# A change to a kernel

A Trainium2 kernel in raw Bass. Each change is traced through the code before it is run; then its result is given, and at the end why.

## The inputs

The reference program's inputs, by name, type and shape:

~~~text
x: float32 [32, 128, 128]
ctx_1024: float32 [32, 128, 128]
mask_BxSxS2_ik1: int32 [32, 128, 128]
L0_attn_phazor_init_re: float32 [128]
L0_attn_phazor_init_im: float32 [128]
L0_attn_phazor_angle: float32 [128]
L0_attn_ln_minus_ln_phazor_abs: float32 [128]
L0_attn_last_conv_re: float32 [128]
L0_attn_last_conv_im: float32 [128]
L0_attn_ln_phazor_scale: float32 [128]
L0_xattn_Wq: float32 [128, 128]
L0_xattn_bq: float32 [128]
L0_xattn_Wk: float32 [128, 128]
L0_xattn_bk: float32 [128]
L0_xattn_Wv: float32 [128, 128]
L0_xattn_bv: float32 [128]
L0_xattn_Wo: float32 [128, 128]
L0_xattn_bo: float32 [128]
L0_ffn_w_gate: float32 [352, 128]
L0_ffn_w_up: float32 [352, 128]
L0_ffn_w_down: float32 [128, 352]
~~~

## The kernel

This version passes the check below. Parts that the changes do not touch are left out, as marked.

~~~python
from contextlib import ExitStack
import concourse.bass as bass
from concourse import mybir
F32 = mybir.dt.float32
BF16 = mybir.dt.bfloat16
I32 = mybir.dt.int32
U32 = mybir.dt.uint32
ALU = mybir.AluOpType
ACT = mybir.ActivationFunctionType
AX_X = mybir.AxisListType.X
P = 128
EPS = 1e-5
BLOCK = 16
TINY_SCALE = 1e-12
MASKED = -float(2 ** 60)
TIE_DOWN = 1.0 + 2.0 ** -22
TWO_PI = 6.283185307179586
TURN = 6.283185
ROUND = 1.5 * 2.0 ** 23
EXPONENT_BITS = 0x7F800000
GRID_MAGIC = 1.5 * 2.0 ** 22
Q_PARTS = (0, 0, 0, 1, 1, 2)
K_PARTS = (0, 1, 2, 0, 1, 0)
def positive(eng, sem, value):
    if isinstance(value, int) and value <= 0:
        return
    eng.wait_ge(sem, value)
def build_decoder(nc, x, ctx_in, mask_in, init_re, init_im, angle, ln_abs, last_re, last_im, ln_scale,
                  Wq, bq, Wk, bk, Wv, bv, Wo, bo, w_gate, w_up, w_down, out):
    B, S, D = x.shape
    H, DK = 16, 8
    G = 4
    NG = H // G
    F = w_gate.shape[0]
    FT = [(c, min(P, F - c)) for c in range(0, F, P)]
    NT = len(FT)
    NC = len(Q_PARTS)
    KROWS = NC * DK
    MROWS = 2
    TAPS = S + 2
    CH = 16
    NCH = D // CH
    WB = (2 * NT * P + F) // BLOCK
    SCALE = DK ** -0.5
    ANGLES = 11
    NORM_STAGES = 5
    STAGES = 9
    WFQ_AFTER = 5
    carry_at = [0]
    parts_dram = nc.dram_tensor("qk_parts", [2, 2, 3, P, S], BF16).ap()
    taps_dram = nc.dram_tensor("padded_taps", [D, 2 * S], F32).ap()
    with ExitStack() as stack:
        def sb(name, shape, dt=F32):
            return stack.enter_context(nc.sbuf_tensor(name, shape, dt))
        def sem(name):
            return stack.enter_context(nc.semaphore(name))
        bank = [stack.enter_context(nc.psum_tensor(f"bank{i}", [P, 512], F32)) for i in range(8)]
        X = sb("X", [P, B, D])
        XN1 = sb("XN1", [P, B, D])
        T = sb("T", [P, D, S])
# ... lines 61 to 74 left out
        MV = sb("MV", [P, B, 2])
        ROW_STAT = [sb(f"ROW_STAT{i}", [P, 4, 6]) for i in range(2)]
        ROW_MV = [sb(f"ROW_MV{i}", [P, 4, 2]) for i in range(2)]
        eps_row = sb("eps_row", [P, 2])
        neg_half = sb("neg_half", [P, B])
        IF = sb("IF", [P, P])
        IP = sb("IP", [P, P])
        zeros = sb("zeros", [P, S])
        FLIP = sb("FLIP", [P, P])
        IB = sb("IB", [P, P], BF16)
        W4 = sb("W4", [P, 4, D])
        WT = sb("WT", [P, 4, D])
        bqk = sb("bqk", [P, 2])
        bqk_dh = sb("bqk_dh", [P, 2])
        BV = sb("BV", [P, D])
        BO = sb("BO", [P, D])
        WF = sb("WF", [P, WB * BLOCK])
        WFQ = sb("WFQ", [P, WB * BLOCK])
        WGU = sb("WGU", [P, 2, F])
        WD = sb("WD", [P, NT, D])
        XN2 = [sb(f"XN2_{i}", [P, D]) for i in range(2)]
        CTX = [sb(f"CTX{i}", [P, D]) for i in range(2)]
        XCT = [sb(f"XCT{i}", [P, 2, S]) for i in range(2)]
        QF = [sb(f"QF{i}", [P, 2, S]) for i in range(2)]
        REST = sb("REST", [P, 2, S])
        PARTS = [sb(f"PARTS{i}", [P, 2, 3, S], BF16) for i in range(2)]
        QS = [sb(f"QS{i}", [P, H, S], BF16) for i in range(4)]
        KS = [sb(f"KS{i}", [P, H, S], BF16) for i in range(4)]
        VZ = [sb(f"VZ{i}", [P, NG, G, 64]) for i in range(4)]
        MI = [sb(f"MI{i}", [P, S], I32) for i in range(2)]
        MB = [sb(f"MB{i}", [P, S], BF16) for i in range(4)]
        NM = [sb(f"NM{i}", [P, H]) for i in range(2)]
        MS = [sb(f"MS{i}", [P, MROWS, H], BF16) for i in range(2)]
        MT = [sb(f"MT{i}", [MROWS * H, S], BF16) for i in range(2)]
        PT = [sb(f"PT{i}", [P, G * S]) for i in range(NG)]
        YC = PT[0:2]
        OT = [sb(f"OT{i}", [P, 2 * S]) for i in range(2)]
        RZ = sb("RZ", [P, H])
        ON = [sb(f"ON{i}", [P, D]) for i in range(2)]
        ONT = [sb(f"ONT{i}", [P, S]) for i in range(2)]
        NB = F // BLOCK
        NX = D // BLOCK
        freed = T[:].rearrange("p d s -> p (d s)")
        taken = [0]
        def again(width):
            taken[0] += width
            return freed[:, taken[0] - width:taken[0]]
        XN3 = [again(D) for i in range(2)]
        XQ = XN1
        XQ1 = [again(D) for i in range(2)]
        XQT = [again(S) for i in range(2)]
        SG = [again(F) for i in range(2)]
        UP = [again(F) for i in range(2)]
        HH = [again(F) for i in range(2)]
        HQ = [again(F) for i in range(2)]
        HQT = [again(NT * S).rearrange("p (j s) -> p j s", j=NT) for i in range(2)]
        OUT = [again(D) for i in range(2)]
        class Quantiser:
            def __init__(self, allocate, width, copies):
                blocks = width // BLOCK
                self.max = allocate(blocks)
                self.nudged = allocate(blocks)
                self.inv = allocate(blocks)
                self.norm = [allocate(width) for i in range(copies)]
                self.power = allocate(width)
                self.magic = allocate(width)
                self.sum = allocate(width)
                self.scale = [allocate(blocks) for i in range(2 * copies)]
                self.grid = [allocate(width) for i in range(copies)]
        q_w_scratch = sb("q_w_scratch", [P, 5 * (NT * P // BLOCK) + 5 * NT * P])
        w_taken = [0]
        def apart(width):
            w_taken[0] += width
            return q_w_scratch[:, w_taken[0] - width:w_taken[0]]
# ... lines 149 to 163 left out
        weights_ready = sem("weights_ready")
        wf_zeroed = sem("wf_zeroed")
        wfq_ready = sem("wfq_ready")
        xn1_ready = sem("xn1_ready")
        yc_ready = sem("yc_ready")
        conv_turned = sem("conv_turned")
        conv_done = sem("conv_done")
        conv_added = sem("conv_added")
        ctx_loaded = [sem(f"ctx_loaded{i}") for i in range(2)]
        mask_loaded = [sem(f"mask_loaded{i}") for i in range(2)]
        xn2_ready = sem("xn2_ready")
        bo_added = sem("bo_added")
        mb_ready = sem("mb_ready")
        xT_done = sem("xT_done")
        xct_ready = sem("xct_ready")
        proj_done = sem("proj_done")
        qf_ready = sem("qf_ready")
        v_ready = sem("v_ready")
        p1_ready = sem("p1_ready")
        rest_ready = sem("rest_ready")
        p2_ready = sem("p2_ready")
        p3_ready = sem("p3_ready")
        parts_out = [sem(f"parts_out{i}") for i in range(2)]
        qk_in = [sem(f"qk_in{i}") for i in range(4)]
        s_done = sem("s_done")
        max_done = sem("max_done")
        m1_ready = sem("m1_ready")
        m2_ready = sem("m2_ready")
        mT_done = sem("mT_done")
        mt_ready = sem("mt_ready")
        m_in = [sem(f"m_in{i}") for i in range(4)]
        st_done = sem("st_done")
        exp_done = sem("exp_done")
        pv_done = sem("pv_done")
        ot_ready = sem("ot_ready")
# ... lines 199 to 229 left out
        hT_done = sem("hT_done")
        hqt_ready = sem("hqt_ready")
        down_done = sem("down_done")
        out_ready = sem("out_ready")
        out_stored = [sem(f"out_stored{i}") for i in range(2)]
        def batch(i, k):
            return 4 * i + k
        def tile_of(i, k):
            return X[:, bass.ds(batch(i, k), 1), :].rearrange("p o d -> p (o d)")
        xT_ps = bank[4][:, 0:2 * S]
        mT_ps = bank[4][0:MROWS * H, 256:256 + S // 2].bitcast(BF16)
        q_ps, k_ps, v_ps = (bank[5][:, j * S:(j + 1) * S] for j in range(3))
        pv_ps = bank[6][:, 0:2 * S]
        oT_ps = bank[7][:, 0:2 * S]
        onT_ps = bank[7][:, 256:384]
        wo_ps = bank[7][:, 384:512]
        block = stack.enter_context(nc.Block())
        FIRST, LAST = -3, B + 2
        LOOP0, LOOPS = 3, 6
        REST0 = LOOP0 + 4 * LOOPS
        assert REST0 + 3 < B
        def attention(eng, step):
            for t in range(FIRST, LOOP0):
                step(0, t)
            with eng.Fori(0, LOOPS) as i:
                for u in range(4):
                    step(i, LOOP0 + u)
            for t in range(REST0, LAST + 1):
                step(0, t)
        def feed_forward(eng, step):
            for t in range(-4, 4):
                step(0, t)
            with eng.Fori(0, (B - 8) // 4) as i:
                for u in range(4):
                    step(i, 4 + u)
            for t in range(B - 4, B + 1):
                step(0, t)
        def there(i, k):
            return not isinstance(i, int) or 0 <= k < B
        @block.sync
        def _(sp):
# ... lines 271 to 288 left out
            def settled():
                sp.wait_ge(x_in, 16 * 4)
            def load_context(i, k):
                if not there(i, k):
                    return
                n = batch(i, k)
                positive(sp, xT_done, n - 1)
                settled()
                sp.dma_start(CTX[k % 2][:], ctx_in[bass.ds(n, 1)].rearrange("b s d -> (b s) d"))\
                    .then_inc(ctx_loaded[k % 2], 16)
            def load_mask(i, k):
                if not there(i, k):
                    return
                n = batch(i, k)
                positive(sp, mb_ready, n - 1)
                settled()
                sp.dma_start(MI[k % 2][:], mask_in[bass.ds(n, 1)].rearrange("b s d -> (b s) d"))\
                    .then_inc(mask_loaded[k % 2], 16)
            def spread(i, k):
                if not there(i, k):
                    return
                n = batch(i, k)
                sp.wait_ge(p3_ready, n + 1)
                settled()
                positive(sp, qk_in[(k - 2) % 4], 16 * 6 * (i + (k - 2) // 4 + 1))
                settled()
                sp.dma_start(parts_dram[k % 2].rearrange("a c p s -> p (a c) s"),
                             PARTS[k % 2][:].rearrange("p a c s -> p (a c) s"))\
                    .then_inc(parts_out[k % 2], 16)
            def gather(i, k):
                if not there(i, k):
                    return
                uses2 = 2 * i + k // 2
                positive(sp, st_done, NG * (batch(i, k) - 3))
                settled()
                sp.wait_ge(parts_out[k % 2], 16 * (uses2 + 1))
                base = (k % 2) * 6 * P * S
                for side, (dst, parts) in enumerate(((QS[k % 4], Q_PARTS), (KS[k % 4], K_PARTS))):
                    row = 0
                    while row < NC:
                        run = 1
                        rise = parts[row + 1] - parts[row] if row + 1 < NC else 0
                        if rise in (0, 1):
                            while row + run < NC and parts[row + run] - parts[row + run - 1] == rise:
                                run += 1
                        src = bass.AP(tensor=parts_dram.tensor,
                                      offset=base + (side * 3 + parts[row]) * P * S,
                                      ap=[[rise * P * S, run], [H * S, DK], [1, H * S]])
                        sp.dma_start(dst[row * DK:(row + run) * DK], src).then_inc(qk_in[k % 4], 16)
                        row += run
            def step(i, t):
                load_mask(i, t + 4)
                load_context(i, t + 5)
                spread(i, t + 3)
                gather(i, t + 3)
            load_context(0, 0)
            load_context(0, 1)
            load_mask(0, 0)
            attention(sp, step)
            def store(i, k):
                k -= 1
                if not there(i, k):
                    return
                n = batch(i, k)
                sp.wait_ge(out_ready, n + 1)
                settled()
                sp.dma_start(out[bass.ds(n, 1)].rearrange("b s d -> (b s) d"), OUT[k % 2])\
                    .then_inc(out_stored[k % 2], 16)
            feed_forward(sp, store)
            for slot in range(2):
                sp.wait_ge(out_stored[slot], 16 * (B // 2))
        @block.gpsimd
        def _(pool):
            pool.memset(IF[:], 0.0).then_inc(pool_ready, 1)
            pool.memset(zeros[:], 0.0).then_inc(pool_ready, 1)
# ... lines 364 to 391 left out
            for slot in range(4):
                pool.affine_select(out=KS[slot][:], in_=KS[slot][:], pattern=[[0, H], [0, S]],
                                   compare_op=ALU.not_equal, fill=1.0, base=-KROWS - 1,
                                   channel_multiplier=1).then_inc(pool_ready, 1)
            def deviation(i, k, before):
                if not there(i, k):
                    return
                n = batch(i, k)
                pool.wait_ge(var2_ready if before else var3_ready, n + 1)
                v = MV[:, bass.ds(n, 1), 1:2].rearrange("p o d -> p (o d)")
                pool.tensor_tensor(v, v, neg_half[:, 0:1], ALU.pow)\
                    .then_inc(rstd2_ready if before else rstd3_ready, 1)
            def prepare(i, k):
                if not there(i, k):
                    return
                n = batch(i, k)
                pool.wait_ge(p2_ready, n + 1)
                pool.tensor_tensor(PARTS[k % 2][:, :, 2, :], REST[:], PARTS[k % 2][:, :, 1, :],
                                   ALU.subtract).then_inc(p3_ready, 1)
            def add_bias(i, k):
                if not there(i, k):
                    return
                pool.wait_ge(xn2_ready, batch(i, k) + 1)
                pool.wait_ge(bias_in, 16 * 4)
                pool.tensor_tensor(tile_of(i, k), tile_of(i, k), BO[:], ALU.add).then_inc(bo_added, 1)
            def scale_back(dst, grid, scale, blocks):
                return pool.tensor_tensor(dst.rearrange("p (b e) -> p b e", e=BLOCK),
                                          grid.rearrange("p (b e) -> p b e", e=BLOCK),
                                          scale.unsqueeze(2).broadcast_to([P, blocks, BLOCK]), ALU.mult)
            def quantised_x(i, k):
                if not there(i, k):
                    return
                n = batch(i, k)
                pool.wait_ge(x_stage, STAGES * (n + 1))
                pool.wait_ge(bias_in, 16 * 4)
                scale_back(XQ[:, bass.ds(n, 1), :].rearrange("p o d -> p (o d)"), q_x.grid[k % 2],
                           q_x.scale[k % 4], NX).then_inc(xq_ready, 1)
            def step(i, t):
                prepare(i, t + 3)
                deviation(i, t - 2, False)
                add_bias(i, t + 3)
                deviation(i, t + 5, True)
                quantised_x(i, t - 3)
            for n in range(2):
                deviation(0, n, True)
            attention(pool, step)
            def ffn_step(i, t):
                if there(i, t + 3):
                    n, slot = batch(i, t + 3), (t + 3) % 2
                    pool.wait_ge(sg_ready, n + 1)
                    pool.wait_ge(up_ready, n + 1)
                    positive(pool, h_norm_stage, NORM_STAGES * (n - 1))
                    pool.tensor_tensor(HH[slot], SG[slot], UP[slot], ALU.mult).then_inc(hh_ready, 1)
                if there(i, t + 1):
                    n, slot = batch(i, t + 1), (t + 1) % 2
                    pool.wait_ge(h_grid_stage, (STAGES - NORM_STAGES) * (n + 1))
                    positive(pool, hT_done, n - 1)
                    scale_back(HQ[slot], q_h.grid[slot], q_h.scale[(t + 1) % 4], NB).then_inc(hq_ready, 1)
            feed_forward(pool, ffn_step)
        @block.scalar
        def _(act):
            for j, v in ((2, angle), (3, ln_abs), (6, ln_scale)):
# ... lines 454 to 468 left out
            for j in range(2):
                act.activation(WT[:, j, :].rearrange("p (d h) -> p d h", h=H),
                               bank[4][:, j * D:(j + 1) * D].rearrange("p (h d) -> p d h", d=DK),
                               ACT.Identity).then_inc(weights_ready, 1)
            act.activation(WT[:, 2:4, :], bank[4][:, 2 * D:4 * D], ACT.Identity).then_inc(weights_ready, 1)
            act.wait_ge(setup_mm, 2)
            act.activation(bqk_dh[:], bank[5][:, 0:2], ACT.Identity).then_inc(weights_ready, 1)
            act.wait_ge(setup_mm, 3)
            act.activation(carryT[:], bank[6][:, 0:D], ACT.Identity).then_inc(weights_ready, 1)
            def take_weights():
                act.wait_ge(setup_mm, 4)
                act.activation(WGU[:, 0, :], bank[6][:, 0:F], ACT.Identity).then_inc(weights_ready, 1)
                act.activation(WGU[:, 1, :], bank[7][:, 0:F], ACT.Identity).then_inc(weights_ready, 1)
                for j, (c, rows) in enumerate(FT):
                    act.activation(WD[0:rows, j, :], bank[3][0:rows, j * D:(j + 1) * D], ACT.Identity)\
                        .then_inc(weights_ready, 1)
            for c in range(NCH):
                act.wait_ge(conv_done, c + 1)
                if c >= 2:
                    act.wait_ge(conv_turned, c - 1)
                act.activation(YC[c % 2][:], bank[c % 2][:], ACT.Identity).then_inc(yc_ready, 1)
                if c == WFQ_AFTER:
                    take_weights()
            def take_xT(i, k):
                if not there(i, k):
                    return
                n = batch(i, k)
                act.wait_ge(xT_done, n + 1)
                positive(act, proj_done, n - 1)
                act.activation(XCT[k % 2][:], xT_ps, ACT.Identity).then_inc(xct_ready, 1)
            def take_qk(i, k):
                if not there(i, k):
                    return
                n = batch(i, k)
                act.wait_ge(proj_done, n + 1)
                positive(act, p3_ready, n - 1)
                act.activation(QF[k % 2][:, 0, :], q_ps, ACT.Identity, bias=bqk_dh[:, 0:1])\
                    .then_inc(qf_ready, 1)
                act.activation(QF[k % 2][:, 1, :], k_ps, ACT.Identity, bias=bqk_dh[:, 1:2])\
                    .then_inc(qf_ready, 1)
            def first_part(i, k):
                if not there(i, k):
                    return
                n = batch(i, k)
                act.wait_ge(qf_ready, 2 * (n + 1))
                positive(act, parts_out[k % 2], 16 * (2 * i + k // 2))
                act.activation(PARTS[k % 2][:, :, 0, :], QF[k % 2][:], ACT.Identity).then_inc(p1_ready, 1)
            def take_mT(i, k):
                if not there(i, k):
                    return
                n = batch(i, k)
                act.wait_ge(mT_done, n + 1)
                positive(act, m_in[(k - 2) % 4], 16 * (i + (k - 2) // 4 + 1))
                act.activation(MT[k % 2][:], mT_ps, ACT.Identity).then_inc(mt_ready, 1)
            def exps(i, k, g):
                if not there(i, k):
                    return
                n = batch(i, k)
                act.wait_ge(st_done, NG * n + g + 1)
                positive(act, pv_done, 2 * n - 2 + g // 2 + 1)
                act.activation(PT[g][:], bank[2 + g % 2][:], ACT.Exp, scale=SCALE).then_inc(exp_done, 1)
            def take_o(i, k):
                if not there(i, k):
                    return
                n = batch(i, k)
                act.wait_ge(pv_done, 2 * n + 2)
                positive(act, oT_done, n - 1)
                act.activation(OT[k % 2][:], pv_ps, ACT.Identity).then_inc(ot_ready, 1)
            def take_on(i, k):
                if not there(i, k):
                    return
                n = batch(i, k)
                act.wait_ge(onT_done, n + 1)
                positive(act, wo_done, n - 1)
                act.activation(ONT[k % 2][:], onT_ps, ACT.Identity).then_inc(ont_ready, 1)
            def max_rows(i, k):
                if not there(i, k):
                    return
                act.wait_ge(mt_ready, batch(i, k) + 1)
                act.dma_start(QS[k % 4][KROWS:KROWS + MROWS], MT[k % 2][:]).then_inc(m_in[k % 4], 16)
            def step(i, t):
                take_o(i, t - 1)
                take_xT(i, t + 3)
                take_qk(i, t + 3)
                exps(i, t, 0)
                first_part(i, t + 3)
                exps(i, t, 1)
                take_on(i, t - 1)
                exps(i, t, 2)
                take_mT(i, t + 1)
                exps(i, t, 3)
                max_rows(i, t + 1)
            attention(act, step)
            def ffn_step(i, t):
                if there(i, t + 4):
                    n, slot = batch(i, t + 4), (t + 4) % 2
                    act.wait_ge(xq_ready, n + 1)
                    positive(act, xqT_done, n - 1)
                    act.activation(XQ1[slot], XQ[:, bass.ds(n, 1), :].rearrange("p o d -> p (o d)"),
                                   ACT.Identity).then_inc(xq1_ready, 1)
                if there(i, t + 3):
                    n, slot = batch(i, t + 3), (t + 3) % 2
                    act.wait_ge(gu_done, n + 1)
                    positive(act, hh_ready, n - 1)
                    act.activation(SG[slot], bank[2 * slot][:, 0:F], ACT.Silu).then_inc(sg_ready, 1)
                    act.activation(UP[slot], bank[2 * slot + 1][:, 0:F], ACT.Identity)\
                        .then_inc(up_ready, 1)
                if there(i, t + 4):
                    n, slot = batch(i, t + 4), (t + 4) % 2
                    act.wait_ge(xqT_done, n + 1)
                    positive(act, gu_done, n - 1)
                    act.activation(XQT[slot], bank[4][:, 0:S], ACT.Identity).then_inc(xqt_ready, 1)
                if there(i, t - 1):
                    n, slot = batch(i, t - 1), (t - 1) % 2
                    act.wait_ge(down_done, n + 1)
                    positive(act, out_stored[slot], 16 * (2 * i + (t - 1) // 2))
                    act.activation(OUT[slot], bank[6 + slot][:, 0:D], ACT.Identity).then_inc(out_ready, 1)
                if there(i, t):
                    n, slot = batch(i, t), t % 2
                    act.wait_ge(hT_done, n + 1)
                    positive(act, down_done, n - 1)
                    act.activation(HQT[slot][:, 0:NT - 1, :], bank[5][:, 0:(NT - 1) * S], ACT.Identity)\
                        .then_inc(hqt_ready, 1)
                    rows = FT[-1][1]
                    act.activation(HQT[slot][0:rows, NT - 1, :], bank[5][0:rows, (NT - 1) * S:NT * S],
                                   ACT.Identity).then_inc(hqt_ready, 1)
            feed_forward(act, ffn_step)
        @block.vector
        def _(dve):
            count = [0]
            def link(ins):
                count[0] += 1
                ins.then_inc(dve_step, 1)
                dve.wait_ge(dve_step, count[0])
            def rounded(dst, src):
                link(dve.tensor_scalar(dst, src, ROUND, ROUND, ALU.add, ALU.subtract))
# ... lines 605 to 619 left out
            link(dve.tensor_tensor(ang[:], ang[:], rnd[:], ALU.subtract))
            assert count[0] == ANGLES
            dve.wait_ge(act_step, 4)
            link(dve.tensor_scalar(col[:, 4:5], col[:, 2:3], -1.0, 1.0, ALU.mult, ALU.add))
# ... lines 624 to 646 left out
            def quantise(stage, q, slot, src, width):
# ... lines 648 to 650 left out
                def b3(a):
                    return a.rearrange("p (b e) -> p b e", e=BLOCK)
                if stage == 0:
                    return dve.tensor_reduce(q.max[:, 0:blocks], b3(src), AX_X, ALU.max,
                                             apply_absolute_value=True)
                if stage == 1:
                    return dve.tensor_scalar(q.nudged[:, 0:blocks], q.max[:, 0:blocks], TIE_DOWN / 6.0,
# ... lines 658 to 697 left out
            def wait_residual(i, k):
                if there(i, k):
                    dve.wait_ge(x2_ready, batch(i, k) + 1)
            def wait_moments(i, k, before):
                if there(i, k):
                    dve.wait_ge(stat2_ready if before else stat3_ready, batch(i, k) + 1)
            def moments(i, k, before):
                if not there(i, k):
                    return
                dve.bn_stats(ROW_STAT[before][:, k % 4, :], tile_of(i, k))\
                    .then_inc(stat2_ready if before else stat3_ready, 1)
            def mean(i, k, before):
                if not there(i, k):
                    return
                dve.bn_aggr(ROW_MV[before][:, k % 4, :], ROW_STAT[before][:, k % 4, :])\
                    .then_inc(mv2_ready if before else mv3_ready, 1)
            def variance(i, k, before):
                if not there(i, k):
                    return
                n = batch(i, k)
                dve.wait_ge(mv2_ready if before else mv3_ready, n + 1)
                dve.tensor_tensor(MV[:, bass.ds(n, 1), :].rearrange("p o d -> p (o d)"),
                                  ROW_MV[before][:, k % 4, :], eps_row[:], ALU.add)\
                    .then_inc(var2_ready if before else var3_ready, 1)
            def norm2(i, k):
                if not there(i, k):
                    return
                n = batch(i, k)
                dve.wait_ge(rstd2_ready, n + 1)
                positive(dve, xT_done, n - 1)
                dve.tensor_scalar(XN2[k % 2][:], tile_of(i, k), MV[:, bass.ds(n, 1), 0:1].rearrange("p o d -> p (o d)"),
                                  MV[:, bass.ds(n, 1), 1:2].rearrange("p o d -> p (o d)"), ALU.subtract, ALU.mult).then_inc(xn2_ready, 1)
            def take_v(i, k):
                if not there(i, k):
                    return
                n = batch(i, k)
                dve.wait_ge(qf_ready, 2 * (n + 1))
                positive(dve, pv_done, 2 * (n - 3))
                vz = VZ[k % 4][:]
                dst = bass.AP(tensor=vz.tensor, offset=vz.offset,
                              ap=[list(vz.ap[0]), [G * 64, NG], [64 + DK, G], [1, DK]])
                dve.tensor_tensor(dst, v_ps.rearrange("p (g j d) -> p g j d", g=NG, j=G),
                                  BV[:].rearrange("p (g j d) -> p g j d", g=NG, j=G), ALU.add)\
                    .then_inc(v_ready, 1)
            def rest(i, k):
                if not there(i, k):
                    return
                n = batch(i, k)
                dve.wait_ge(p1_ready, n + 1)
                positive(dve, p3_ready, n)
                dve.tensor_tensor(REST[:], QF[k % 2][:], PARTS[k % 2][:, :, 0, :], ALU.subtract)\
                    .then_inc(rest_ready, 1)
            def second_part(i, k):
                if not there(i, k):
                    return
                dve.wait_ge(rest_ready, batch(i, k) + 1)
                dve.tensor_copy(PARTS[k % 2][:, :, 1, :], REST[:]).then_inc(p2_ready, 1)
            def mask_bias(i, k):
                if not there(i, k):
                    return
                n = batch(i, k)
                dve.wait_ge(mask_loaded[k % 2], 16 * (2 * i + k // 2 + 1))
                positive(dve, st_done, NG * (n - 3))
                dve.tensor_scalar(MB[k % 4][:], MI[k % 2][:], 0, MASKED, ALU.is_equal, ALU.mult)\
                    .then_inc(mb_ready, 1)
            def maxima(i, k, g):
                if not there(i, k):
                    return
                n = batch(i, k)
                dve.wait_ge(s_done, NG * n + g + 1)
                if g == 0:
                    positive(dve, m2_ready, n - 1)
                dve.tensor_reduce(NM[k % 2][:, G * g:G * (g + 1)],
                                  bank[g % 2][:].rearrange("p (h s) -> p h s", h=G), AX_X, ALU.max,
                                  negate=True).then_inc(max_done, 1)
            def max_parts(i, k):
                if not there(i, k):
                    return
                n = batch(i, k)
                dve.wait_ge(max_done, NG * (n + 1))
                positive(dve, mT_done, n - 1)
                dve.tensor_copy(MS[k % 2][:, 0, :], NM[k % 2][:]).then_inc(m1_ready, 1)
                dve.wait_ge(m1_ready, n + 1)
                dve.tensor_tensor(MS[k % 2][:, 1, :], NM[k % 2][:], MS[k % 2][:, 0, :],
                                  ALU.subtract).then_inc(m2_ready, 1)
            def normalise(i, k):
                if not there(i, k):
                    return
                n = batch(i, k)
                dve.wait_ge(oT_done, n + 1)
                o4 = oT_ps.rearrange("p (g z h d) -> p g z h d", g=NG, z=2, h=G)
                dve.reciprocal(RZ[:].rearrange("p (g h) -> p g h", g=NG), o4[:, :, 1, :, 0])\
                    .then_inc(rz_ready, 1)
                dve.wait_ge(rz_ready, n + 1)
                positive(dve, onT_done, n - 1)
                dve.tensor_tensor(ON[k % 2][:].rearrange("p (g h d) -> p g h d", g=NG, h=G),
                                  o4[:, :, 0, :, :],
                                  RZ[:].rearrange("p (g h) -> p g h", g=NG).unsqueeze(3)
                                  .broadcast_to([P, NG, G, DK]), ALU.mult).then_inc(on_ready, 1)
            def residual(i, k):
                if not there(i, k):
                    return
                n = batch(i, k)
                dve.wait_ge(wo_done, n + 1)
                dve.wait_ge(bo_added, n + 1)
                dve.tensor_tensor(tile_of(i, k), wo_ps, tile_of(i, k), ALU.add).then_inc(x2_ready, 1)
            def norm3(i, k):
                if not there(i, k):
                    return
                n = batch(i, k)
                dve.wait_ge(rstd3_ready, n + 1)
                dve.tensor_scalar(XN3[k % 2], tile_of(i, k), MV[:, bass.ds(n, 1), 0:1].rearrange("p o d -> p (o d)"),
                                  MV[:, bass.ds(n, 1), 1:2].rearrange("p o d -> p (o d)"),
                                  ALU.subtract, ALU.mult).then_inc(xn3_ready, 1)
            def quantise_x(i, k, stage):
                if not there(i, k):
                    return
                n = batch(i, k)
                if stage == 0:
                    dve.wait_ge(xn3_ready, n + 1)
                else:
                    dve.wait_ge(x_stage, STAGES * n + stage)
                quantise(stage, q_x, k % 4, XN3[k % 2], D).then_inc(x_stage, 1)
            def step(i, t):
                maxima(i, t + 1, 0)
                norm3(i, t - 3)
                moments(i, t + 5, True)
                wait_moments(i, t - 2, False)
                maxima(i, t + 1, 1)
                mean(i, t - 2, False)
                maxima(i, t + 1, 2)
                quantise_x(i, t - 3, 0)
                wait_moments(i, t + 5, True)
                normalise(i, t - 1)
                mean(i, t + 5, True)
                rest(i, t + 3)
                quantise_x(i, t - 3, 1)
                maxima(i, t + 1, 3)
                second_part(i, t + 3)
                max_parts(i, t + 1)
                variance(i, t - 2, False)
                take_v(i, t + 3)
                quantise_x(i, t - 3, 2)
                variance(i, t + 5, True)
                quantise_x(i, t - 3, 3)
                norm2(i, t + 4)
                quantise_x(i, t - 3, 4)
                residual(i, t - 1)
                quantise_x(i, t - 3, 5)
                mask_bias(i, t + 3)
                wait_residual(i, t - 1)
                quantise_x(i, t - 3, 6)
                moments(i, t - 1, False)
                quantise_x(i, t - 3, 7)
                quantise_x(i, t - 3, 8)
            for n in range(2):
                moments(0, n, True)
                wait_moments(0, n, True)
                mean(0, n, True)
                variance(0, n, True)
            norm2(0, 0)
            attention(dve, step)
            def divide(i, k, stage):
                if not there(i, k):
                    return
                n = batch(i, k)
                if stage == 0:
                    dve.wait_ge(hh_ready, n + 1)
                else:
                    dve.wait_ge(h_norm_stage, NORM_STAGES * n + stage)
                quantise(stage, q_h, k % 4, HH[k % 2], F).then_inc(h_norm_stage, 1)
            def round_to_grid(i, k, stage):
                if not there(i, k):
                    return
                n = batch(i, k)
                if stage == NORM_STAGES:
                    dve.wait_ge(h_norm_stage, NORM_STAGES * (n + 1))
                    positive(dve, hq_ready, n - 1)
                else:
                    dve.wait_ge(h_grid_stage, (STAGES - NORM_STAGES) * n + stage - NORM_STAGES)
                quantise(stage, q_h, k % 4, HH[k % 2], F).then_inc(h_grid_stage, 1)
            def ffn_step(i, t):
                divide(i, t + 2, 0)
                round_to_grid(i, t + 1, 5)
                divide(i, t + 2, 1)
                round_to_grid(i, t + 1, 6)
                divide(i, t + 2, 2)
                divide(i, t + 2, 3)
                round_to_grid(i, t + 1, 7)
                divide(i, t + 2, 4)
                round_to_grid(i, t + 1, 8)
            feed_forward(dve, ffn_step)
        @block.tensor
        def _(pe):
# ... lines 892 to 897 left out
            pe.matmul(bank[5][:, 0:2], IP[:], bqk[:],
                      start=True, stop=True).then_inc(setup_mm, 1)
            pe.wait_ge(dve_step, carry_at[0])
            pe.transpose(bank[6][:, 0:D], carry[:], IF[:]).then_inc(setup_mm, 1)
            pe.wait_ge(weights_ready, 5)
            pe.wait_ge(xn1_ready, 1)
            def turn_conv(c):
                acc = bank[4 + c % 2]
                if c >= 2:
                    pe.wait_ge(conv_added, c - 1)
                pe.matmul(acc[:], FLIP[:],
                          carryT[:, c * CH:(c + 1) * CH].unsqueeze(2).broadcast_to([P, CH, B]),
                          start=True, stop=False, skip_group_check=True)
                pe.wait_ge(yc_ready, c + 1)
                for q in range(CH // 4):
                    mm = pe.matmul(acc[:, q * S:(q + 1) * S], YC[c % 2][:, q * S:(q + 1) * S], IF[:],
                                   start=False, stop=(q == CH // 4 - 1), skip_group_check=True)
                mm.then_inc(conv_turned, 1)
            def turn_weights():
                pe.wait_ge(wfq_ready, 3)
                for side in range(2):
                    for j, (c, rows) in enumerate(FT):
                        at = (side * NT + j) * P
                        pe.transpose(bank[6 + side][:, c:c + rows], WFQ[0:rows, at:at + P], IF[0:rows, 0:rows])
                for j, (c, rows) in enumerate(FT):
                    at = 2 * NT * P + c
                    mm = pe.transpose(bank[3][0:rows, j * D:(j + 1) * D], WFQ[:, at:at + rows], IF[:])
                mm.then_inc(setup_mm, 1)
            for c in range(NCH):
# ... lines 927 to 929 left out
                for q in range(CH // 4):
                    for j in range(4):
                        d = c * CH + 4 * q + j
                        row = T[:, d, :]
                        mm = pe.matmul(bank[c % 2][B * j:B * (j + 1), q * S:(q + 1) * S], XN1[:, :, d],
                                       bass.AP(tensor=row.tensor, offset=row.offset + S - 1,
                                               ap=[list(row.ap[0]), [-1, S]]),
                                       start=True, stop=True, skip_group_check=True)
                mm.then_inc(conv_done, 1)
                if c >= 1:
                    turn_conv(c - 1)
                if c == WFQ_AFTER:
                    turn_weights()
            turn_conv(NCH - 1)
            pe.wait_ge(weights_ready, 7 + NT)
            pe.wait_ge(pool_ready, 22 + 4 * (1 + G) + 4)
            pe.wait_ge(conv_added, NCH)
            def turn_x(i, k):
                if not there(i, k):
                    return
                n = batch(i, k)
                pe.wait_ge(xn2_ready, n + 1)
                pe.wait_ge(ctx_loaded[k % 2], 16 * (2 * i + k // 2 + 1))
                positive(pe, mt_ready, n - 2)
                pe.transpose(xT_ps[:, 0:S], XN2[k % 2][:], IF[:])
                pe.transpose(xT_ps[:, S:2 * S], CTX[k % 2][:], IF[:]).then_inc(xT_done, 1)
            def project(i, k):
                if not there(i, k):
                    return
                n = batch(i, k)
                pe.wait_ge(xct_ready, n + 1)
                positive(pe, v_ready, n)
                pe.matmul(q_ps, WT[:, 0, :], XCT[k % 2][:, 0, :], start=True, stop=True)
                pe.matmul(k_ps, WT[:, 1, :], XCT[k % 2][:, 1, :], start=True, stop=True)
                pe.matmul(v_ps, XCT[k % 2][:, 1, :], WT[:, 2, :], start=True, stop=True)\
                    .then_inc(proj_done, 1)
            def scores(i, k, g):
                if not there(i, k):
                    return
                n = batch(i, k)
                acc = bank[g % 2]
                if g == 0:
                    pe.wait_ge(mb_ready, n + 1)
                    pe.wait_ge(qk_in[k % 4], 16 * 6 * (i + k // 4 + 1))
                positive(pe, max_done, NG * n + g - 1)
                pe.matmul(acc[:], IB[:], MB[k % 4][:].unsqueeze(1).broadcast_to([P, G, S]),
                          start=True, stop=False, skip_group_check=True)
                for j in range(G):
                    h = G * g + j
                    mm = pe.matmul(acc[:, j * S:(j + 1) * S], QS[k % 4][0:KROWS, h, :],
                                   KS[k % 4][0:KROWS, h, :], start=False, stop=(j == G - 1),
                                   skip_group_check=True)
                mm.then_inc(s_done, 1)
            def scores_T(i, k, g):
                if not there(i, k):
                    return
                n = batch(i, k)
                acc = bank[2 + g % 2]
                if g == 0:
                    pe.wait_ge(m_in[k % 4], 16 * (i + k // 4 + 1))
                positive(pe, exp_done, NG * n + g - 1)
                pe.matmul(acc[:], MB[k % 4][:], IB[:].unsqueeze(1).broadcast_to([P, G, S]),
                          start=True, stop=False, skip_group_check=True)
                for j in range(G):
                    h = G * g + j
                    mm = pe.matmul(acc[:, j * S:(j + 1) * S], KS[k % 4][:, h, :], QS[k % 4][:, h, :],
                                   start=False, stop=(j == G - 1), skip_group_check=True)
                mm.then_inc(st_done, 1)
            def turn_max(i, k):
                if not there(i, k):
                    return
                n = batch(i, k)
                pe.wait_ge(m2_ready, n + 1)
                pe.wait_ge(xct_ready, min(n + 3, B) if isinstance(n, int) else n + 3)
                pe.transpose(mT_ps, MS[k % 2][:].rearrange("p c h -> p (c h)"), IB[:]).then_inc(mT_done, 1)
            def weigh_v(i, k, r):
                if not there(i, k):
                    return
                n = batch(i, k)
                if r == 0:
                    pe.wait_ge(v_ready, n + 1)
                    positive(pe, ot_ready, n)
                pe.wait_ge(exp_done, NG * n + 2 * r + 2)
                for j in range(G):
                    for c in range(2):
                        g = 2 * r + c
                        mm = pe.matmul(pv_ps[64 * c:64 * c + 64, r * S:(r + 1) * S], VZ[k % 4][:, g, j, :],
                                       PT[g][:, j * S:(j + 1) * S], start=(j == 0), stop=(j == G - 1),
                                       skip_group_check=True)
                mm.then_inc(pv_done, 1)
            def turn_o(i, k):
                if not there(i, k):
                    return
                n = batch(i, k)
                pe.wait_ge(ot_ready, n + 1)
                positive(pe, x2_ready, n)
                for r in range(2):
                    mm = pe.transpose(oT_ps[:, r * S:(r + 1) * S], OT[k % 2][:, r * S:(r + 1) * S], IF[:])
                mm.then_inc(oT_done, 1)
            def turn_on(i, k):
                if not there(i, k):
                    return
                n = batch(i, k)
                pe.wait_ge(on_ready, n + 1)
                pe.transpose(onT_ps, ON[k % 2][:], IF[:]).then_inc(onT_done, 1)
            def project_o(i, k):
                if not there(i, k):
                    return
                n = batch(i, k)
                pe.wait_ge(ont_ready, n + 1)
                pe.matmul(wo_ps, ONT[k % 2][:], WT[:, 3, :], start=True, stop=True).then_inc(wo_done, 1)
            def step(i, t):
                scores(i, t + 1, 0)
                turn_x(i, t + 3)
                weigh_v(i, t - 1, 1)
                scores(i, t + 1, 1)
                scores(i, t + 1, 2)
                turn_o(i, t - 1)
                project(i, t + 3)
                scores_T(i, t, 0)
                scores_T(i, t, 1)
                scores(i, t + 1, 3)
                scores_T(i, t, 2)
                turn_on(i, t - 1)
                weigh_v(i, t, 0)
                turn_max(i, t + 1)
                scores_T(i, t, 3)
                project_o(i, t - 1)
            attention(pe, step)
            pe.wait_ge(x2_ready, B)
            def ffn_step(i, t):
                if there(i, t + 3):
                    n, slot = batch(i, t + 3), (t + 3) % 2
                    pe.wait_ge(xqt_ready, n + 1)
                    positive(pe, up_ready, n - 1)
                    for side in range(2):
                        mm = pe.matmul(bank[2 * slot + side][:, 0:F], XQT[slot], WGU[:, side, :],
                                       start=True, stop=True)
                    mm.then_inc(gu_done, 1)
                if there(i, t + 4):
                    n, slot = batch(i, t + 4), (t + 4) % 2
                    pe.wait_ge(xq1_ready, n + 1)
                    positive(pe, xqt_ready, n)
                    pe.transpose(bank[4][:, 0:S], XQ1[slot], IF[:]).then_inc(xqT_done, 1)
                if there(i, t - 1):
                    n, slot = batch(i, t - 1), (t - 1) % 2
                    positive(pe, out_ready, n - 1)
                    pe.matmul(bank[6 + slot][:, 0:D], IF[:], tile_of(i, t - 1), start=True, stop=False)
                    pe.wait_ge(hqt_ready, 2 * (n + 1))
                    for j, (c, rows) in enumerate(FT):
                        mm = pe.matmul(bank[6 + slot][:, 0:D], HQT[slot][0:rows, j, :], WD[0:rows, j, :],
                                       start=False, stop=(j == NT - 1))
                    mm.then_inc(down_done, 1)
                if there(i, t):
                    n, slot = batch(i, t), t % 2
                    pe.wait_ge(hq_ready, n + 1)
                    positive(pe, hqt_ready, 2 * n)
                    for j, (c, rows) in enumerate(FT):
                        mm = pe.transpose(bank[5][0:rows, j * S:(j + 1) * S], HQ[slot][:, c:c + rows], IF[:])
                    mm.then_inc(hT_done, 1)
            feed_forward(pe, ffn_step)
_INS = ['x', 'ctx_1024', 'mask_BxSxS2_ik1', 'L0_attn_phazor_init_re', 'L0_attn_phazor_init_im',
# ... lines 1092 to 1095 left out
_OUTS = [((32, 128, 128), 'float32')]
def kernel(**inputs):
# ... lines 1098 to 1100 left out
    from concourse.bass_utils import run_bass_kernel_spmd as _run
    nc = _bacc.Bacc("TRN2", target_bir_lowering=False, num_devices=1)
    arrays, args = {}, []
    for name in _INS:
        a = _np.ascontiguousarray(inputs[name])
        arrays[f"in_{name}_dram"] = a
        args.append(nc.dram_tensor(f"in_{name}_dram", a.shape, _mybir.dt.from_np(a.dtype), kind="ExternalInput").ap())
    for i, (shape, dtype) in enumerate(_OUTS):
        dt = _mybir.dt.from_np(_np.dtype(dtype))
        args.append(nc.dram_tensor(f"out_{i}_dram", shape, dt, kind="ExternalOutput").ap())
# ... lines 1111 to 1115 left out
~~~

## The check

Each version is built for the chip and then run in the instruction-level simulator with its race detector on. The run must end, and the outputs must be finite and agree with the reference within bounds. A version can fail by a data race, a semaphore race, a deadlock, NaN or inf, wrong values, a read of memory that it has not written, or a refusal by the build. The simulator fills memory that was never written with NaN and refuses most reads of bytes that still belong to an earlier tile.

## Change 1, to the kernel above

~~~diff
--- before.py
+++ after.py
@@ -178,6 +178,7 @@
         xct_ready = sem("xct_ready")
         proj_done = sem("proj_done")
         qf_ready = sem("qf_ready")
+        v_done = sem("v_done")
         v_ready = sem("v_ready")
         p1_ready = sem("p1_ready")
         rest_ready = sem("rest_ready")
@@ -244,10 +245,10 @@
         onT_ps = bank[7][:, 256:384]
         wo_ps = bank[7][:, 384:512]
         block = stack.enter_context(nc.Block())
-        FIRST, LAST = -3, B + 2
+        FIRST, LAST = -4, B + 2
         LOOP0, LOOPS = 3, 6
         REST0 = LOOP0 + 4 * LOOPS
-        assert REST0 + 3 < B
+        assert REST0 + 4 < B
         def attention(eng, step):
             for t in range(FIRST, LOOP0):
                 step(0, t)
@@ -337,13 +338,11 @@
                         sp.dma_start(dst[row * DK:(row + run) * DK], src).then_inc(qk_in[k % 4], 16)
                         row += run
             def step(i, t):
+                gather(i, t + 3)
+                load_context(i, t + 5)
                 load_mask(i, t + 4)
-                load_context(i, t + 5)
-                spread(i, t + 3)
-                gather(i, t + 3)
+                spread(i, t + 4)
             load_context(0, 0)
-            load_context(0, 1)
-            load_mask(0, 0)
             attention(sp, step)
             def store(i, k):
                 k -= 1
@@ -427,13 +426,12 @@
                 scale_back(XQ[:, bass.ds(n, 1), :].rearrange("p o d -> p (o d)"), q_x.grid[k % 2],
                            q_x.scale[k % 4], NX).then_inc(xq_ready, 1)
             def step(i, t):
-                prepare(i, t + 3)
                 deviation(i, t - 2, False)
+                deviation(i, t + 5, True)
+                prepare(i, t + 4)
                 add_bias(i, t + 3)
-                deviation(i, t + 5, True)
                 quantised_x(i, t - 3)
-            for n in range(2):
-                deviation(0, n, True)
+            deviation(0, 0, True)
             attention(pool, step)
             def ffn_step(i, t):
                 if there(i, t + 3):
@@ -494,7 +492,7 @@
                     return
                 n = batch(i, k)
                 act.wait_ge(xT_done, n + 1)
-                positive(act, proj_done, n - 1)
+                positive(act, v_done, n - 1)
                 act.activation(XCT[k % 2][:], xT_ps, ACT.Identity).then_inc(xct_ready, 1)
             def take_qk(i, k):
                 if not there(i, k):
@@ -548,11 +546,11 @@
                 act.dma_start(QS[k % 4][KROWS:KROWS + MROWS], MT[k % 2][:]).then_inc(m_in[k % 4], 16)
             def step(i, t):
                 take_o(i, t - 1)
-                take_xT(i, t + 3)
-                take_qk(i, t + 3)
+                take_xT(i, t + 4)
+                take_qk(i, t + 4)
                 exps(i, t, 0)
-                first_part(i, t + 3)
                 exps(i, t, 1)
+                first_part(i, t + 4)
                 take_on(i, t - 1)
                 exps(i, t, 2)
                 take_mT(i, t + 1)
@@ -731,7 +729,8 @@
                 if not there(i, k):
                     return
                 n = batch(i, k)
-                dve.wait_ge(qf_ready, 2 * (n + 1))
+                dve.wait_ge(v_done, n + 1)
+                dve.wait_ge(qf_ready, 2 * (min(n + 2, B) if isinstance(n, int) else n + 2))
                 positive(dve, pv_done, 2 * (n - 3))
                 vz = VZ[k % 4][:]
                 dst = bass.AP(tensor=vz.tensor, offset=vz.offset,
@@ -825,36 +824,35 @@
                 wait_moments(i, t - 2, False)
                 maxima(i, t + 1, 1)
                 mean(i, t - 2, False)
+                wait_moments(i, t + 5, True)
                 maxima(i, t + 1, 2)
+                mean(i, t + 5, True)
+                variance(i, t - 2, False)
+                normalise(i, t - 1)
+                variance(i, t + 5, True)
                 quantise_x(i, t - 3, 0)
-                wait_moments(i, t + 5, True)
-                normalise(i, t - 1)
-                mean(i, t + 5, True)
-                rest(i, t + 3)
+                take_v(i, t + 3)
                 quantise_x(i, t - 3, 1)
                 maxima(i, t + 1, 3)
-                second_part(i, t + 3)
+                quantise_x(i, t - 3, 2)
                 max_parts(i, t + 1)
-                variance(i, t - 2, False)
-                take_v(i, t + 3)
-                quantise_x(i, t - 3, 2)
-                variance(i, t + 5, True)
+                rest(i, t + 4)
                 quantise_x(i, t - 3, 3)
-                norm2(i, t + 4)
+                second_part(i, t + 4)
                 quantise_x(i, t - 3, 4)
                 residual(i, t - 1)
                 quantise_x(i, t - 3, 5)
+                wait_residual(i, t - 1)
                 mask_bias(i, t + 3)
-                wait_residual(i, t - 1)
+                moments(i, t - 1, False)
                 quantise_x(i, t - 3, 6)
-                moments(i, t - 1, False)
+                norm2(i, t + 5)
                 quantise_x(i, t - 3, 7)
                 quantise_x(i, t - 3, 8)
-            for n in range(2):
-                moments(0, n, True)
-                wait_moments(0, n, True)
-                mean(0, n, True)
-                variance(0, n, True)
+            moments(0, 0, True)
+            wait_moments(0, 0, True)
+            mean(0, 0, True)
+            variance(0, 0, True)
             norm2(0, 0)
             attention(dve, step)
             def divide(i, k, stage):
@@ -950,19 +948,21 @@
                 n = batch(i, k)
                 pe.wait_ge(xn2_ready, n + 1)
                 pe.wait_ge(ctx_loaded[k % 2], 16 * (2 * i + k // 2 + 1))
-                positive(pe, mt_ready, n - 2)
+                positive(pe, mt_ready, n - 3)
                 pe.transpose(xT_ps[:, 0:S], XN2[k % 2][:], IF[:])
                 pe.transpose(xT_ps[:, S:2 * S], CTX[k % 2][:], IF[:]).then_inc(xT_done, 1)
             def project(i, k):
-                if not there(i, k):
-                    return
-                n = batch(i, k)
-                pe.wait_ge(xct_ready, n + 1)
-                positive(pe, v_ready, n)
-                pe.matmul(q_ps, WT[:, 0, :], XCT[k % 2][:, 0, :], start=True, stop=True)
-                pe.matmul(k_ps, WT[:, 1, :], XCT[k % 2][:, 1, :], start=True, stop=True)
-                pe.matmul(v_ps, XCT[k % 2][:, 1, :], WT[:, 2, :], start=True, stop=True)\
-                    .then_inc(proj_done, 1)
+                n = batch(i, k)
+                if there(i, k - 1):
+                    positive(pe, v_ready, n - 1)
+                    positive(pe, qf_ready, 2 * n)
+                    pe.matmul(v_ps, XCT[(k - 1) % 2][:, 1, :], WT[:, 2, :], start=True, stop=True)\
+                        .then_inc(v_done, 1)
+                if there(i, k):
+                    pe.wait_ge(xct_ready, n + 1)
+                    pe.matmul(q_ps, WT[:, 0, :], XCT[k % 2][:, 0, :], start=True, stop=True)
+                    pe.matmul(k_ps, WT[:, 1, :], XCT[k % 2][:, 1, :], start=True, stop=True)\
+                        .then_inc(proj_done, 1)
             def scores(i, k, g):
                 if not there(i, k):
                     return
@@ -1000,7 +1000,7 @@
                     return
                 n = batch(i, k)
                 pe.wait_ge(m2_ready, n + 1)
-                pe.wait_ge(xct_ready, min(n + 3, B) if isinstance(n, int) else n + 3)
+                pe.wait_ge(xct_ready, min(n + 4, B) if isinstance(n, int) else n + 4)
                 pe.transpose(mT_ps, MS[k % 2][:].rearrange("p c h -> p (c h)"), IB[:]).then_inc(mT_done, 1)
             def weigh_v(i, k, r):
                 if not there(i, k):
@@ -1040,12 +1040,12 @@
                 pe.matmul(wo_ps, ONT[k % 2][:], WT[:, 3, :], start=True, stop=True).then_inc(wo_done, 1)
             def step(i, t):
                 scores(i, t + 1, 0)
-                turn_x(i, t + 3)
+                turn_x(i, t + 4)
                 weigh_v(i, t - 1, 1)
                 scores(i, t + 1, 1)
                 scores(i, t + 1, 2)
                 turn_o(i, t - 1)
-                project(i, t + 3)
+                project(i, t + 4)
                 scores_T(i, t, 0)
                 scores_T(i, t, 1)
                 scores(i, t + 1, 3)
~~~

### Trace

1. The hunks, in order.
- New semaphore `v_done`.
- `FIRST` becomes -4, and the assert becomes 27+4 < 32, which holds. The loop covers t = 3..26, so the largest batch is t+5 = 31.
- SP order is gather(t+3), load_context(t+5), load_mask(t+4), spread(t+4); only context 0 stays in the prologue.
- Pool runs prepare at t+4, after deviation(t+5); the prologue keeps batch 0.
- `take_xT` guards XCT with `v_done`.
- ACT runs take_xT, take_qk and first_part at t+4.
- `take_v` waits on `v_done` n+1 and `qf_ready` 2(n+2).
- DVE is reordered: rest and second_part at t+4, norm2 at t+5.
- `turn_x` guards bank 4 with `mt_ready` n-3.
- `project(k)` does V of k-1, then Q and K of k, in bank 5.
- `turn_max` waits on `xct_ready` n+4.
- PE runs turn_x and project at t+4.

2. Coverage. At t = -4 SP loads context 1 and mask 0 and spreads batch 0; DVE and Pool do the statistics and norm2 of batch 1. These replace the removed prologue calls. At t = 28, project(32) has there(31) true and there(32) false, so V of batch 31 is produced. Its waits, `v_ready` 31 and `qf_ready` 64, are reachable. take_v(31) at t = 28 needs `qf_ready` 2·min(33,32) = 64. In the loop k-1 ≥ 6, so no slot index is negative.

3. Can the waits form a cycle inside step t?
- PE: turn_x(t+4) needs `xn2_ready` t+5, from norm2(t+4) at step t-1. It needs `mt_ready` t+1, from take_mT(t) at step t-1, and a context issued at step t-1.
- project(t+4) needs `v_ready` t+3 (take_v(t+2), step t-1), `qf_ready` 2(t+4) (step t-1), and take_xT(t+4). That one needs `v_done` t+3, the V of t+2 from step t-1.
- DVE take_v(t+3) needs project and take_qk(t+4) of step t. Before it DVE needs scores 0..2 and turn_o(t-1), all ahead of project on PE. Those PE items need only maxima 0 of this step and older counts.
- Pool deviation(t-2) and deviation(t+5) need the two variance calls, which stand early in the DVE step. prepare(t+4) needs second_part(t+4), which needs rest(t+4), which needs `p3_ready` t+4 from step t-1. norm2(t+5) at the end needs deviation(t+5), which Pool issues before prepare.
- first_part(t+4) needs `parts_out` of spread(t+2), issued at step t-2. It stands after exps(t,1), whose scores_T need `m_in` from step t-1. max_parts(t+1) precedes rest, so turn_max is not behind rest.
- SP: gather(t+3) needs `st_done` 4t, from step t-1. load_context(t+5) needs `xT_done` t+4, from step t-1. scores(t+1,0) needs gather(t+1), from step t-2.
- turn_max(t+1) needs `xct_ready` t+5, from take_xT(t+4) in the same step, early on ACT.
No cycle appears in the first, middle or last trips.

4. Bank 4 holds `xT_ps` and `mT_ps`. PE order is turn_x(n), turn_max(n-3), turn_x(n+1). turn_max(m) waits on `xct_ready` m+4, which is take_xT(m+3) complete. turn_x(n) waits on `mt_ready` n-3, which is take_mT(n-4) complete, and that implies take_xT(n-1) was complete. For n ≤ 3 the wait is skipped. Is turn_x(1) ordered after take_xT(0)? project(0) at t = -4 waits on `xct_ready` 1 and stands before turn_x(1) on PE, which closes it.

5. Bank 5. project(n) writes V(n-1) after take_v(n-2) (`v_ready` n-1) and after take_qk(n-1) (`qf_ready` 2n). Q and K of n follow on the same queue behind those waits. ACT reads them after `proj_done` n+1. DVE reads V(n-1) only after `qf_ready` 2(n+1), so after ACT's reads of Q and K of n, and so after PE's writes. The next PE write waits for both readers. project(0) skips the guards, with bank 5 last used in the setup, behind `conv_added` NCH. The Trainium skill's page "PSUM — Partial Sum Buffer" states that a first matmul clears the written-bits, not the data, so V survives the later `start=True` matmuls.

6. XCT slot k%2. take_xT(n) overwrites the slot of n-2. Its readers are Q and K of n-2 in project(n-2) and V(n-2) in project(n-1). `v_done` n-1 marks V(n-2) complete. The same page states that matmuls complete in program order, so Q and K of n-2 are complete too. V(k-1) reads its slot behind the earlier `xct_ready` k wait.

7. PARTS, REST, parts_dram, QS and KS. These keep their waits by batch number. spread(n) waits on `qk_in` of gather(n-2), which read that DRAM slot and is issued at step t-1. gather(n) overwrites the slot of n-4 after `st_done` 4(n-3). Those counts cover scores_T(n-4). MI is guarded by `mb_ready` n-1, and CTX by `xT_done` n-1.

8. Tile n of X. norm2(n) reads it, then add_bias(n) writes it after `xn2_ready` n+1. moments(n) came before norm2 through the chain stat2, mv2, var2, rstd2. XN2 is guarded by `xT_done` n-1. XN3 reuse: norm3(n+2) follows quantise_x(n+1) stage waits on `x_stage`, which are kept. `quantise` is partly left out and is not judged.

9. ROW_STAT and ROW_MV, slot k%4. mean(t+5) still follows wait_moments(t+5), and mean(t-2) follows wait_moments(t-2). moments(t-1, False) still follows wait_residual. A slot is reused four steps later, after DVE has passed `mv2_ready`, `rstd2_ready` and `rstd3_ready` waits for the older batch. That orders the reuse.

10. RZ, written by the reciprocal in normalise(n) and read by the multiply of normalise(n-1). normalise(n) waits on `oT_done` n+1. turn_o(n) waits on `x2_ready` n, which follows wo, ont, onT and `on_ready` of n-1. The order is unchanged and holds.

11. DMA semaphores: can a wait be met by two different transfers?
- `ctx_loaded` slot: load n+2 is issued after `xT_done` n+1, which follows PE's wait for load n.
- `parts_out` slot: spread(n+2) is issued after SP's gather(n) waited for spread(n). first_part(n+2) waits for that value before spread(n+2), through p1, p2 and p3.
- `qk_in` slot: gather(n+4) follows `st_done` of batch n, so it follows PE's wait. spread(n+2) on SP waits before it.
- `mask_loaded`: load n+2 follows `mb_ready` n+1.
Each wait precedes the next increments.

12. QF. take_qk(n) overwrites the slot of n-2 after `p3_ready` n-1, which follows rest(n-2) and first_part(n-2). VZ keeps `pv_done` 2(n-3). The left-out setup waits are satisfied on each queue before its attention loop, or through the same chains as batch 0.

13. No printed line leaves an access unordered, and no cycle was found. The riskiest new access is the DVE read of `v_ps` in bank 5 beside ACT's reads of the next batch's Q and K. `dve.wait_ge(qf_ready, 2 * (min(n + 2, B) ...))` closes it on one side and `positive(pe, v_ready, n - 1)` on the other. The version should pass; a race in a part left out is the remaining possibility.

Verdict before the run: it passes the check (chance of passing: 85 in 100).

### Result

The version passed the check.

## Why change 1 passed

A near version failed with a data race:

~~~text
PsumBankConflict: PSUM bank conflict (core 0): Activation READ(bank5) and the earlier PE WRITE(bank5) both use PSUM bank 5, partitions 0-31, and nothing orders them: the earlier instruction is PE instruction #192 and engine Activation is only synchronized with PE instructions through #191.
Prior Instruction I-3671 :  PE Matmult out=[dt.float32@bank5_set+256:[[512, 128], [1, 128]]] in=[dt.float32@WT_set+256:[[512, 128], [1, 128]], dt.float32@XCT0_set+128:[[256, 128], [1, 128]]] start_tensor_calc=True stop_tensor_calc=True tile_size=(128, 128) tile_position=(0, 0)  update:S[v_done]++1
[cut]
~~~

From that version to this one:

~~~diff
--- before.py
+++ after.py
@@ -954,15 +954,14 @@
             def project(i, k):
                 n = batch(i, k)
+                if there(i, k - 1):
+                    positive(pe, v_ready, n - 1)
+                    positive(pe, qf_ready, 2 * n)
+                    pe.matmul(v_ps, XCT[(k - 1) % 2][:, 1, :], WT[:, 2, :], start=True, stop=True)\
+                        .then_inc(v_done, 1)
                 if there(i, k):
                     pe.wait_ge(xct_ready, n + 1)
-                    positive(pe, v_ready, n - 1)
-                    positive(pe, qf_ready, 2 * n)
                     pe.matmul(q_ps, WT[:, 0, :], XCT[k % 2][:, 0, :], start=True, stop=True)
                     pe.matmul(k_ps, WT[:, 1, :], XCT[k % 2][:, 1, :], start=True, stop=True)\
                         .then_inc(proj_done, 1)
-                if there(i, k - 1):
-                    positive(pe, v_ready, n - 1)
-                    pe.matmul(v_ps, XCT[(k - 1) % 2][:, 1, :], WT[:, 2, :], start=True, stop=True)\
-                        .then_inc(v_done, 1)
             def scores(i, k, g):
                 if not there(i, k):
~~~

The weakest place is bank 5, which holds `q_ps`, `k_ps` and `v_ps`. The Trainium skill's page "PSUM — Partial Sum Buffer" states that two engines on one bank and quadrant collide even at disjoint columns, and that matmuls complete in program order. The message applies the same bank rule.

`take_qk` is ordered behind this `project` call only by `proj_done` n+1 (its other wait, `p3_ready`, is for an older batch), so that increment must cover every write of `project` to the bank. In the starting kernel it sat on the `v_ps` matmul, the last of three. Here it sits on `pe.matmul(k_ps, ...)`, and the `v_ps` matmul of batch k-1 is issued first, so the increment still comes last.

The near version issued the `v_ps` matmul after `.then_inc(proj_done, 1)`. Its message names that write: `bank5_set+256` is `v_ps`, `WT_set+256` is `WT[:, 2, :]`, `XCT0_set+128` is `XCT[0][:, 1, :]`, and the update is `v_done`. ScalarE was synchronized through #191 and the write is #192. The reader is cut from the message; it is likely `take_qk(1)` against V of batch 0.

With V first, `positive(pe, qf_ready, 2 * n)` and `positive(pe, v_ready, n - 1)` keep it behind the earlier ScalarE and VectorE reads. A run on the chip: not run.

The trace in hindsight. Step 5 decided it: it placed V before Q and K and the ScalarE read after `proj_done` n+1. It never asked whether the V write of the same `project` call could meet that read, and step 13 named the VectorE read as riskiest instead.

Step 3 is false in "need only maxima 0 of this step and older counts": turn_o(t-1) waits on `ot_ready` t, raised by take_o(t-1) in the same step. No cycle follows, since take_o is first on ScalarE and its weigh_v(t-1, 1) precedes turn_o.

Steps 5 (`conv_added`), 8 (`quantise`) and 12 (setup waits) rested on left-out lines. The pass settles step 13's doubt about those parts for the simulator only.

To carry over. When a matmul is moved or given its own semaphore inside a PSUM bank that another engine reads, check that the counts each reader waits on cover the last matmul into that bank before the read, directly or through another engine's wait, as `qf_ready` does for `take_v`. Disjoint columns of one bank and quadrant give no protection.
